# A change to a kernel

A Trainium2 kernel in raw Bass. Each change is traced through the code before it is run; then its result is given, and at the end why.

## The inputs

From the reference program:

~~~python
kernel_name = 'mk_gnn_resnorm_d2_gnn_r8_069c86'
~~~

The reference program's inputs, by name, type and shape:

~~~text
x: float32 [1250, 512]
src: int32 [21250]
dst: int32 [21250]
L0_gnn_W: float32 [512, 512]
L0_gnn_a: float32 [1024, 1]
L0_gnn_base_w: float32 [512, 512]
L0_gnn_spline_w: float32 [512, 512, 8]
L1_gnn_W1: float32 [512, 512]
L1_gnn_b1: float32 [512]
L1_gnn_W2: float32 [512, 512]
L1_gnn_b2: float32 [512]
L1_gnn_gamma: float32 [512]
L1_gnn_beta: float32 [512]
~~~

## The kernel

This version passes the check below. Parts that the changes do not touch are left out, as marked.

~~~python
import concourse.bass as bass
from concourse import mybir
from contextlib import ExitStack
F32 = mybir.dt.float32
R32 = mybir.dt.float32r
F16 = mybir.dt.float16
U16 = mybir.dt.uint16
I32 = mybir.dt.int32
ALU = mybir.AluOpType
ACT = mybir.ActivationFunctionType
AX = mybir.AxisListType
N = 1250
F = 512
P = 125
J = N // P
FT = F // 128
E = 21250
KC = E // P
CPB = KC // J
SLACK = 2
NB = 6
CH = 3
W = 418
NP = CH * W
EROWS = 85
EH = KC // EROWS
NS = 8
GRID_STEP = 2.0 / 5
GRID_0 = -3 * GRID_STEP - 1.0
SLOPE = 0.2
ABSENT = 1e30
EPS = 1e-5
HALF = J // 2
HW = HALF * P
STEPS = FT * (NS + 1)
IOTA = N + 2 * P
def at_least(eng, sem, value):
    if isinstance(value, int) and value <= 0:
        return
    eng.wait_ge(sem, value)
class CountingSemaphores:
    def __init__(self, sem, kind):
        self.onehot_ready = sem(kind + "_onehot_ready")
        self.chunks_summed = sem(kind + "_chunks_summed")
        self.block_taken = sem(kind + "_block_taken")
        self.turned = sem(kind + "_turned")
        self.turn_taken = sem(kind + "_turn_taken")
        self.masked = sem(kind + "_masked")
        self.max_ready = sem(kind + "_max_ready")
def pipeline(steps, *parts):
    for slot in range(-max(lead for lead, _ in parts), steps):
        for lead, part in parts:
            if 0 <= slot + lead < steps:
                part(slot + lead)
def gnn_kernel(nc, x, src, dst, W0, a0, base_w, spline_w, W1, b1, W2, b2, gamma, beta, out):
    ctx = ExitStack()
    with ctx:
        def keep(name, shape, dt):
            return ctx.enter_context(nc.sbuf_tensor(name, shape, dt))
        def region(name, size, *lives):
            made = []
            for life in lives:
                with ExitStack() as stack:
                    made += [stack.enter_context(nc.sbuf_tensor(*t)) for t in life]
            keep(name, [128, size // 4], F32)
            return made
        def sem(name):
            return ctx.enter_context(nc.semaphore(name))
        x_f = keep("x_f", [P, J, F], F32)
        crc = keep("crc", [P, J, NP], U16)
        ident = keep("ident", [128, 128], F32)
        ones = keep("ones", [128, 128], F32)
        ones_r = keep("ones_r", [128, 128], R32)
        ec = keep("ec", [P, 2, KC + 4], F32)
        st = keep("st", [P, 2, J], F32)
        wa = keep("wa", [128, 2, FT], F32)
        mx = keep("mx", [P, J], F32)
        mxb = keep("mxb", [P, J, J], F32)
        flag = keep("flag", [1, 1], I32)
        absent = keep("absent", [128, 1], F32)
        knot = keep("knot", [128, NS], F32)
        eps = keep("eps", [128, 1], F32)
        cols = keep("cols", [128, 4, FT], F32)
        stats = keep("stats", [P, J, 6], F32)
        mv = keep("mv", [P, J, 2], F32)
        rstd = keep("rstd", [P, J], F32)
        bstats = keep("bstats", [128, FT, CH, 6], F32)
        bmv = keep("bmv", [128, FT, 2], F32)
        bsc = keep("bsc", [128, FT, 2], F32)
        (oh_src, oh_dst, stage, iota, w_st,
         raw0, base0, raw1, base1, w1h, w1l, w2h, w2l) = region(
            "place_1", 36864,
            [("oh_src", [P, NB, NP], F16), ("oh_dst", [P, NB, 2 * P], F16), ("stage", [P, NP], F32),
             ("iota", [P, IOTA], F16), ("w_st", [128, FT, F], F32)],
            [("raw0", [128, FT, 1024], F32), ("base0", [128, FT, 128], F32),
             ("raw1", [128, FT, 1024], F32), ("base1", [128, FT, 128], F32)],
            [("w1h", [128, FT, F], R32), ("w1l", [128, FT, F], R32),
             ("w2h", [128, FT, F], R32), ("w2l", [128, FT, F], R32)])
        (dgn, ct, vb, ab, bb, sb_, w12, a1) = region(
            "place_2", 25088,
            [("dgn", [P, 2, J, P], F32)],
            [("ct", [P, J, NP], U16)],
            [("vb", [128, 2, HW], F32), ("ab", [128, 3, HW], F32), ("bb", [128, 2, HW], F32),
             ("sb_", [128, 3, HW], F32)],
            [("w12", [128, 2, FT, F], F32), ("a1", [128, FT, W], F32)])
        (pen, tm, t_b, wk, ph, pl, rden, wh, wl, bh, bl, a1h, a1l, ch, ch2, cl) = region(
            "place_3", 20096,
            [("pen", [P, J, P], F32), ("tm", [P, J, P], F32), ("t_b", [P, NP], F32)],
            [("wk", [P, 5, W], F32), ("ph", [P, 2, W], R32), ("pl", [P, 2, W], R32),
             ("rden", [128, W], F32)],
            [("wh", [128, 2, F], R32), ("wl", [128, 2, F], R32),
             ("bh", [128, 2, HW], R32), ("bl", [128, 2, HW], R32)],
            [("a1h", [128, FT, W], R32), ("a1l", [128, FT, W], R32),
             ("ch", [P, 2, W], R32), ("ch2", [P, W], R32), ("cl", [P, W], R32)])
        (s_b, zm_b, m_b, u_b, cb, hh, hl) = region(
            "place_4", 15072,
            [("s_b", [P, NP], F32), ("zm_b", [P, NP], F32), ("m_b", [P, NP], F32)],
            [("u_b", [128, 2, HW], F32), ("cb", [128, 3, HW], F32)],
            [("hh", [128, FT, W], R32), ("hl", [128, FT, W], R32)])
        (xh, xl, raw2, base2, raw3, base3, x1h, x1l) = region(
            "place_5", 40960,
            [("xh", [P, J, F], R32), ("xl", [P, J, F], R32)],
            [("raw2", [128, FT, 1024], F32), ("base2", [128, FT, 128], F32),
             ("raw3", [128, FT, 1024], F32), ("base3", [128, FT, 128], F32)],
            [("x1h", [P, J, F], R32), ("x1l", [P, J, F], R32)])
        (e_i, e_f, a_row, dga, junk, lob, hib, viol, agg, zt) = region(
            "place_6", 20096,
            [("e_i", [EROWS, 2, EH * P], I32), ("e_f", [EROWS, 2, EH * P], F32),
             ("a_row", [1, 2 * F], F32), ("dga", [128, 2, FT, 128], F32), ("junk", [128, 2, F], F32),
             ("lob", [P, KC + 18], F32), ("hib", [P, KC + 18], F32), ("viol", [P, KC + 2], F32)],
            [("agg", [128, FT, NP], F32)],
            [("zt", [128, FT, NP], F32)])
        raws = [raw0, raw1, raw2, raw3]
        bases = [base0, base1, base2, base3]
        ps = ctx.enter_context(nc.psum_tensor("ps", [128, 8, 512], F32))
        edges_in = sem("edges_in"); x_in = sem("x_in"); w_in = sem("w_in"); a_in = sem("a_in")
        cols_in = sem("cols_in"); raw_in = [sem(f"raw{i}_in") for i in range(FT)]; w12_in = sem("w12_in")
        consts = sem("consts"); consts_v = sem("consts_v"); edges_f = sem("edges_f"); edges_t = sem("edges_t")
        edges_ready = sem("edges_ready")
        a_wide = sem("a_wide"); wa_ready = sem("wa_ready"); dga_ready = sem("dga_ready")
        wa_wide = sem("wa_wide"); st_ready = sem("st_ready"); dgn_ready = sem("dgn_ready")
        st_wide = sem("st_wide"); st_rows = sem("st_rows"); viol_step = sem("viol_step")
        viol_sum = sem("viol_sum"); flag_ready = sem("flag_ready")
        x_hi_ready = sem("x_hi_ready"); x_lo_ready = sem("x_lo_ready")
        fast, slow = CountingSemaphores(sem, "fast"), CountingSemaphores(sem, "slow")
        mx_ready = sem("mx_ready"); zm_step = sem("zm_step"); zm_wide = sem("zm_wide")
        zm_row = sem("zm_row"); m_row = sem("m_row"); diag_added = sem("diag_added")
        low = sem("low"); leaky = sem("leaky"); shifted = sem("shifted"); exped = sem("exped")
        p_ready = sem("p_ready"); p_hi = sem("p_hi"); p_lo = sem("p_lo"); p_used = sem("p_used")
        den_step = sem("den_step"); rden_ready = sem("rden_ready"); agg_ready = sem("agg_ready")
        u_ready = sem("u_ready"); dist = sem("dist"); clipped = sem("clipped"); squared = sem("squared"); silu_ready = sem("silu_ready")
        cubed = sem("cubed"); basis = sem("basis"); basis_hi = sem("basis_hi"); basis_lo = sem("basis_lo")
        w_turned = sem("w_turned"); w_hi = sem("w_hi"); w_lo = sem("w_lo"); step_used = sem("step_used")
        added = sem("added"); ln_stat = sem("ln_stat"); ln_var = sem("ln_var"); ln_std = sem("ln_std")
        ln_rstd = sem("ln_rstd"); x1_ready = sem("x1_ready")
        x1_hi = sem("x1_hi"); x1_lo = sem("x1_lo"); mlp_hi = sem("mlp_hi"); mlp_lo = sem("mlp_lo")
        c_hi = sem("c_hi"); wide_hi = sem("wide_hi"); wide_lo = sem("wide_lo"); wide_used = sem("wide_used"); c_used = sem("c_used");
        h_hi = sem("h_hi"); h_lo = sem("h_lo"); m1_sum = sem("m1_sum"); a1_ready = sem("a1_ready")
        a1_hi = sem("a1_hi"); a1_lo = sem("a1_lo"); m2_sum = sem("m2_sum"); z_ready = sem("z_ready")
        bn_stat = sem("bn_stat"); bn_var = sem("bn_var"); bn_std = sem("bn_std"); bn_step = sem("bn_step")
        bn_ready = sem("bn_ready"); z_normed = sem("z_normed"); z_turned = sem("z_turned")
        out_stat = sem("out_stat"); out_var = sem("out_var"); out_std = sem("out_std"); out_rstd = sem("out_rstd")
        out_added = sem("out_added"); out_ready = sem("out_ready"); stored = sem("stored")
        PSW = [(3 * par, 3 * par + 3) for par in range(2)]
        def wide(par):
            return ps[0:P, PSW[par][0]:PSW[par][1], 0:W]
        def rows(t):
            return t.rearrange("p (c w) -> p c w", w=W)
        ROUNDS = ((0, 4), (4, 8), (8, J))
        def turn_block(pe, sems, b, r0, apart=1):
            at_least(pe, sems.block_taken, b + 1)
            for r, (lo, hi) in enumerate(ROUNDS):
                bank = 6 + (r0 + r) % 2
                at_least(pe, sems.turn_taken, 3 * b + r - apart)
                for n, rt in enumerate(range(lo, hi)):
                    last = pe.transpose(ps[0:P, bank, n * P:(n + 1) * P], stage[:, rt * P:(rt + 1) * P],
                                        ident[0:P, 0:P])
                last.then_inc(sems.turned, 1)
        def take_block(act, sems, b, summed, par):
            at_least(act, sems.chunks_summed, summed)
            at_least(act, sems.turned, 3 * b)
            act.activation(rows(stage[:, :]), wide(par), ACT.Copy)
            act.activation(ct[:, bass.ds(b, 1), :].rearrange("p o (c w) -> p (o c) w", w=W), wide(par),
                           ACT.Copy).then_inc(sems.block_taken, 1)
        def take_turned(act, sems, b, r0):
            for r, (lo, hi) in enumerate(ROUNDS):
                bank = 6 + (r0 + r) % 2
                at_least(act, sems.turned, 3 * b + r + 1)
                bankv = ps[0:P, bank, 0:(hi - lo) * P].rearrange("p (n c) -> p n c", c=P)
                act.activation(crc[:, lo:hi, bass.ds(b * P, P)], bankv, ACT.Copy)
                if r == 0:
                    at_least(act, sems.masked, b)
                act.activation(pen[:, lo:hi, :], bankv, ACT.Relu, bias=absent[0:P, :],
                               scale=-ABSENT).then_inc(sems.turn_taken, 1)
        def mask_block(pool, sems, b):
            at_least(pool, sems.turn_taken, 3 * (b + 1))
            at_least(pool, sems.max_ready, b)
            trow = t_b[:, bass.ds(b * P, P)].rearrange("p (o c) -> p o c", o=1).broadcast_to([P, J, P])
            pool.tensor_tensor(tm[:, :, :], trow, pen[:, :, :], ALU.subtract).then_inc(sems.masked, 1)
        def max_block(dve, sems, b):
            at_least(dve, sems.masked, b + 1)
            dve.tensor_reduce(mxb[:, :, bass.ds(b, 1)], tm[:, :, :], AX.X, ALU.max).then_inc(sems.max_ready, 1)
        def chunk_free(b, m):
            if m >= NB:
                return CPB * b + m - NB + 3
            if isinstance(b, int) and b == 0:
                return (0, 0, 0, 0, 1, 2)[m]
            before = (12, 13, 14, 15, 16, 11)[m]
            return CPB * (b - 1) + before + 3
        def each_pair(eng, body):
            body(0, True, False)
            with eng.Fori(1, J // 2 - 1) as i:
                body(i, False, False)
            body(J // 2 - 1, False, True)
        FIRST_SLOT = 4
        SUMMED = KC + SLACK
        def widths(c):
            return min(W, N - c * W)
        def chunk(c):
            return slice(c * W, (c + 1) * W)
        def diagonal(dve, diag, col, p, tiles):
            eye = ident[0:p, 0:p].rearrange("p (o c) -> p o c", o=1).broadcast_to([p, tiles, p])
            val = col.rearrange("p (t o) -> p t o", o=1).broadcast_to([p, tiles, p])
            return dve.tensor_tensor(diag, eye, val, ALU.mult)
        def layer_stats(dve, ready, stat, var, h):
            for j in range(h * HALF, (h + 1) * HALF):
                dve.wait_ge(ready, j + 1)
                dve.bn_stats(stats[:, j, :], x_f[:, j, :]).then_inc(stat, 1)
            for j in range(h * HALF, (h + 1) * HALF):
                dve.wait_ge(stat, j + 1)
                dve.bn_aggr(mv[:, j, :], stats[:, j, :]).then_inc(var, 1)
        def layer_std(act, var, std, h):
            act.wait_ge(var, (h + 1) * HALF)
            act.activation(rstd[:, h * HALF:(h + 1) * HALF], mv[:, h * HALF:(h + 1) * HALF, 1], ACT.Sqrt,
                           bias=eps[0:P, :]).then_inc(std, 1)
        def layer_scale(dve, std, step, ready, h):
            half = slice(h * HALF, (h + 1) * HALF)
            dve.wait_ge(std, h + 1)
            dve.reciprocal(rstd[:, half], rstd[:, half]).then_inc(step, 1)
            dve.wait_ge(step, h + 1)
            for j in range(h * HALF, (h + 1) * HALF):
                dve.tensor_scalar(x_f[:, j, :], x_f[:, j, :], mv[:, j, 0:1], rstd[:, j:j + 1],
                                  ALU.subtract, ALU.mult).then_inc(ready, 1)
        def spline(q):
            return q - q // (NS + 1) - 1
        def is_silu(q):
            return q % (NS + 1) == 0
        def each_block(eng, body):
            body(0)
            with eng.Fori(1, J) as b:
                body(b)
        block = ctx.enter_context(nc.Block())
        @block.sync
        def _(sp):
            for i, v in enumerate((src, dst)):
                sp.dma_start(e_i[:, i, :], v.rearrange("(q w) -> q w", w=EH * P)).then_inc(edges_in, 16)
# ... lines 257 to 265 left out
            def load_raw(it):
                sp.dma_start(raws[it][:, :, :], sw[:, :, it * 1024:(it + 1) * 1024]).then_inc(raw_in[it], 16)
                sp.dma_start(bases[it][:, :, :], bw[:, :, it * 128:(it + 1) * 128]).then_inc(raw_in[it], 16)
            sp.wait_ge(zm_row, 1)
            load_raw(0)
            load_raw(1)
            sp.wait_ge(p_used, CH * J)
            load_raw(2)
            load_raw(3)
# ... lines 275 to 284 left out
        def _(pool):
# ... lines 286 to 301 left out
            pool.iota(hib[:, 0:(J + 1) * CPB], [[P, J + 1], [0, CPB]], base=P, channel_multiplier=0,
                      allow_small_or_imprecise_dtypes=True)
            for c in range(NS):
                last = pool.memset(knot[:, c:c + 1], -float(c + 2))
            last.then_inc(consts, 1)
            pool.wait_ge(x_hi_ready, 1)
            pool.tensor_tensor(xl[:, :, :], x_f[:, :, :], xh[:, :, :].bitcast(F32), ALU.subtract)\
                .then_inc(x_lo_ready, 1)
            pool.wait_ge(st_rows, 2)
            def pair(i, first, last):
                for par in range(2):
                    mask_block(pool, fast, 2 * i + par)
# ... lines 314 to 316 left out
            with pool.If(general != 0):
                each_block(pool, lambda b: mask_block(pool, slow, b))
                pool.nop()
            def low_part(q):
                pool.wait_ge(p_hi, q + 1)
                at_least(pool, p_used, q - 1)
                pool.tensor_tensor(pl[:, q % 2, :], wk[:, q % 5, :], ph[:, q % 2, :].bitcast(F32),
                                   ALU.subtract).then_inc(p_lo, 1)
            pipeline(CH * J, (1, low_part))
            def basis_sum(q):
                if not is_silu(q):
                    pool.wait_ge(cubed, spline(q) + 1)
                    pool.tensor_tensor(sb_[:, q % 3, :], sb_[:, q % 3, :], bb[:, spline(q) % 2, :],
                                       ALU.add).then_inc(basis, 1)
            def basis_low(q):
                pool.wait_ge(basis_hi, q + 1)
                at_least(pool, step_used, q - 1)
                pool.tensor_tensor(bl[:, q % 2, :], sb_[:, q % 3, :], bh[:, q % 2, :].bitcast(F32),
                                   ALU.subtract).then_inc(basis_lo, 1)
            pool.wait_ge(agg_ready, CH * (FT + 1))
            pipeline(2 * STEPS, (1, basis_low), (2, basis_sum))
            def hidden_low(c, t):
                pool.wait_ge(a1_hi, c * FT + t + 1)
                at_least(pool, m2_sum, c)
                pool.tensor_tensor(a1l[:, t, :], a1[:, t, :], a1h[:, t, :].bitcast(F32),
                                   ALU.subtract).then_inc(a1_lo, 1)
            for j in range(J):
                pool.wait_ge(x1_hi, j + 1)
                pool.tensor_tensor(x1l[:, j, :], x_f[:, j, :], x1h[:, j, :].bitcast(F32),
                                   ALU.subtract).then_inc(x1_lo, 1)
            for c in range(CH):
                for t in range(FT):
                    hidden_low(c, t)
        @block.scalar
        def _(act):
            act.wait_ge(consts, 4)
            act.activation(ones_r[:, :], ones[:, :], ACT.Copy).then_inc(consts_v, 1)
            act.wait_ge(x_in, 16)
            act.activation(xh[:, :, :], x_f[:, :, :], ACT.Copy).then_inc(x_hi_ready, 1)
            for i, row in enumerate((s_b, t_b)):
                act.wait_ge(st_wide, i + 1)
                for c in range(CH):
                    last = act.activation(row[:, c * W:c * W + widths(c)], ps[0:P, 3 * i + c, 0:widths(c)], ACT.Copy)
                last.then_inc(st_rows, 1)
            def pair(i, first, last):
                for par in range(2):
                    b = 2 * i + par
                    if not (first and par == 0):
                        take_turned(act, fast, b - 1, 1 - par)
                    take_block(act, fast, b, CPB * (b + 1) + SLACK, par)
# ... lines 367 to 371 left out
                def general_block(b):
                    take_block(act, slow, b, KC * (b + 1), 0)
                    take_turned(act, slow, b, 0)
# ... lines 375 to 380 left out
            def high_part(q):
                act.wait_ge(p_ready, q + 1)
                at_least(act, p_used, q - 1)
                act.activation(ph[:, q % 2, :], wk[:, q % 5, :], ACT.Copy).then_inc(p_hi, 1)
            def exponential(q):
                act.wait_ge(shifted, q + 1)
                act.activation(wk[:, q % 5, :], wk[:, q % 5, :], ACT.Exp).then_inc(exped, 1)
            pipeline(CH * J, (1, high_part), (3, exponential))
            def distance(q):
                if not is_silu(q):
                    n = spline(q)
                    act.wait_ge(u_ready, n // NS + 1)
                    at_least(act, clipped, n - 1)
                    act.activation(vb[:, n % 2, :], u_b[:, n // NS % 2, :], ACT.Abs,
                                   bias=knot[:, n % NS:n % NS + 1]).then_inc(dist, 1)
            def square(q):
                at_least(act, basis_lo, q - 2)
                if is_silu(q):
                    g, it = q // STEPS, q % STEPS // (NS + 1)
                    act.activation(sb_[:, q % 3, :], agg[:, it, g * HW:(g + 1) * HW], ACT.Silu)\
                       .then_inc(silu_ready, 1)
                    return
                n = spline(q)
                act.wait_ge(clipped, n + 1)
                at_least(act, basis, n - 1)
                act.activation(sb_[:, q % 3, :], ab[:, n % 3, :], ACT.Square)
                act.activation(bb[:, n % 2, :], cb[:, n % 3, :], ACT.Square).then_inc(squared, 1)
            def weight_high(q):
                act.wait_ge(w_turned, q + 1)
                at_least(act, step_used, q - 1)
                act.activation(wh[:, q % 2, :], ps[:, 5 + q % 2, :], ACT.Copy).then_inc(w_hi, 1)
            def basis_high(q):
                if is_silu(q):
                    act.wait_ge(silu_ready, q // (NS + 1) + 1)
                else:
                    act.wait_ge(basis, spline(q) + 1)
                at_least(act, step_used, q - 1)
                act.activation(bh[:, q % 2, :], sb_[:, q % 3, :], ACT.Copy).then_inc(basis_hi, 1)
            Q = 2 * STEPS
            act.wait_ge(agg_ready, CH * (FT + 1))
            pipeline(Q, (1, basis_high), (1, weight_high), (3, square), (5, distance),
                     (0, lambda q: layer_std(act, ln_var, ln_std, 0) if q == STEPS + 10 else None))
            layer_std(act, ln_var, ln_std, 1)
            def count_high(q):
                at_least(act, c_used, q - 1)
                act.activation(ch[:, q % 2, :], crc[:, q % J, chunk(q // J)], ACT.Copy).then_inc(c_hi, 1)
            def h_high(c):
                for t in range(FT):
                    act.wait_ge(c_used, (c + 1) * J)
                    at_least(act, m1_sum, c * FT)
                    act.activation(hh[:, t, :], ps[:, t, 0:W], ACT.Copy).then_inc(h_hi, 1)
            def hidden(c, t):
                act.wait_ge(m1_sum, c * FT + t + 1)
                at_least(act, a1_lo, (c - 1) * FT + t + 1)
                at_least(act, m2_sum, c * FT)
                act.activation(a1[:, t, :], ps[:, 4 + t, 0:W], ACT.Relu, bias=cols[:, 0, t:t + 1]).then_inc(a1_ready, 1)
            def hidden_high(c, t):
                act.wait_ge(a1_ready, c * FT + t + 1)
                act.activation(a1h[:, t, :], a1[:, t, :], ACT.Copy).then_inc(a1_hi, 1)
            def take_z(c):
                for t in range(FT):
                    act.wait_ge(m2_sum, c * FT + t + 1)
                    act.activation(zt[:, t, chunk(c)], ps[:, 4 + t, 0:W], ACT.Identity,
                                   bias=cols[:, 1, t:t + 1]).then_inc(z_ready, 1)
            def wide_counts_high(c):
                with act.If(general != 0):
                    for j in range(J):
                        at_least(act, wide_used, c * J + j)
                        act.activation(ch2[:, :], crc[:, j, chunk(c)], ACT.Copy).then_inc(wide_hi, 1)
                    act.nop()
            act.wait_ge(cols_in, 64)
# ... lines 452 to 479 left out
            act.wait_ge(bn_var, FT)
            act.activation(bsc[:, :, 0], bmv[:, :, 1], ACT.Sqrt, bias=eps[:, :]).then_inc(bn_std, 1)
            act.wait_ge(bn_ready, 1)
            for t in range(2):
# ... lines 484 to 488 left out
        def _(dve):
# ... lines 490 to 503 left out
            dve.wait_ge(viol_step, 3)
            dve.tensor_reduce(viol[:, KC:KC + 1], viol[:, 0:KC], AX.X, ALU.max).then_inc(viol_step, 1)
            dve.wait_ge(w_in, 16)
            dve.wait_ge(a_wide, 1)
# ... lines 508 to 517 left out
            dve.wait_ge(viol_sum, 1)
            dve.tensor_scalar(flag[:, :], ps[0:1, 7, 500:501], 1.0, None, ALU.min).then_inc(flag_ready, 1)
            dve.wait_ge(wa_wide, 1)
            dve.wait_ge(x_in, 16)
# ... lines 522 to 531 left out
            def onehot(sems, k, slot, window, width):
                dve.tensor_scalar(oh_src[:, slot, :], iota[:, 0:NP], ec[:, 0, bass.ds(k, 1)], None, ALU.is_equal)
                dve.tensor_scalar(oh_dst[:, slot, 0:width], iota[:, bass.ds(window * P, width)],
                                  ec[:, 1, bass.ds(k, 1)], None, ALU.is_equal).then_inc(sems.onehot_ready, 1)
            for k in range(SLACK):
                onehot(fast, k, FIRST_SLOT + k, 0, P)
            def pair(i, first, last):
                for par in range(2):
                    b = 2 * i + par
                    for m in range(CPB):
                        at_least(dve, fast.chunks_summed, chunk_free(b, m))
                        onehot(fast, CPB * b + m + SLACK, m % NB, b, P if m < CPB - 2 * SLACK else 2 * P)
                        if m == 3 and not first:
                            max_block(dve, fast, b - 2)
# ... lines 546 to 551 left out
                def general_block(b):
                    at_least(dve, slow.chunks_summed, KC * b)
                    onehot(slow, 0, 0, b, P)
                    with dve.Fori(1, KC) as k:
                        dve.wait_ge(slow.chunks_summed, KC * b + k)
                        onehot(slow, k, 0, b, P)
                    max_block(dve, slow, b)
# ... lines 559 to 563 left out
            dve.wait_ge(fast.turn_taken, 3 * J)
            dve.tensor_reduce(mx[:, :], mxb[:, :, :], AX.X, ALU.max).then_inc(zm_step, 1)
            dve.wait_ge(zm_step, 1)
            dve.tensor_tensor(mx[:, :], mx[:, :], st[:, 0, :], ALU.add).then_inc(zm_step, 1)
            dve.wait_ge(zm_step, 2)
            diagonal(dve, tm[:, :, :], mx[:, :], P, J).then_inc(zm_step, 1)
            for rt in range(J):
                last = dve.tensor_tensor(crc[:, rt, rt * P:(rt + 1) * P], crc[:, rt, rt * P:(rt + 1) * P],
                                         ident[0:P, 0:P], ALU.add)
            last.then_inc(diag_added, 1)
            dve.wait_ge(zm_row, 1)
            dve.scalar_tensor_tensor(m_b[:, :], zm_b[:, :], SLOPE, zm_b[:, :], ALU.mult, ALU.max).then_inc(m_row, 1)
            def lower(q):
                at_least(dve, p_lo, q - 4)
                dve.scalar_tensor_tensor(wk[:, q % 5, :], s_b[:, chunk(q // J)], st[:, 1, q % J:q % J + 1],
                                         zm_b[:, chunk(q // J)], ALU.add, ALU.min).then_inc(low, 1)
            def leak(q):
                dve.wait_ge(low, q + 1)
                dve.scalar_tensor_tensor(wk[:, q % 5, :], wk[:, q % 5, :], SLOPE, wk[:, q % 5, :],
                                         ALU.mult, ALU.max).then_inc(leaky, 1)
            def shift(q):
                dve.wait_ge(leaky, q + 1)
                dve.tensor_tensor(wk[:, q % 5, :], wk[:, q % 5, :], m_b[:, chunk(q // J)],
                                  ALU.subtract).then_inc(shifted, 1)
            def weigh(q):
                dve.wait_ge(exped, q + 1)
                dve.tensor_tensor(wk[:, q % 5, :], wk[:, q % 5, :], ct[:, q % J, chunk(q // J)],
                                  ALU.mult).then_inc(p_ready, 1)
            def normalise(c):
                dve.wait_ge(p_used, (c + 1) * J)
                dve.tensor_scalar(rden[:, :], ps[:, FT, 0:W], 0.5, None, ALU.max).then_inc(agg_ready, 1)
                dve.wait_ge(agg_ready, c * (FT + 1) + 1)
                dve.reciprocal(rden[:, :], rden[:, :]).then_inc(rden_ready, 1)
                dve.wait_ge(rden_ready, c + 1)
                for t in range(FT):
                    dve.tensor_tensor(agg[:, t, chunk(c)], ps[:, t, 0:W], rden[:, :], ALU.mult)\
                       .then_inc(agg_ready, 1)
            dve.wait_ge(m_row, 1)
            pipeline(CH * J, (3, shift), (4, lower), (2, weigh), (4, leak),
                     (-1, lambda q: normalise(q // J) if q % J == J - 1 and q // J < CH - 1 else None))
            normalise(CH - 1)
            def position(n):
                at_least(dve, dist, NS * (n - 1))
                g, it = n // FT, n % FT
                dve.tensor_scalar(u_b[:, n % 2, :], agg[:, it, g * HW:(g + 1) * HW], 1.0 / GRID_STEP,
                                  -GRID_0 / GRID_STEP, ALU.mult, ALU.add).then_inc(u_ready, 1)
            def clip(q):
                if not is_silu(q):
                    n = spline(q)
                    dve.wait_ge(dist, n + 1)
                    at_least(dve, cubed, n - 2)
                    dve.tensor_scalar(ab[:, n % 3, :], vb[:, n % 2, :], 2.0, 0.0, ALU.subtract, ALU.min)
                    dve.tensor_scalar(cb[:, n % 3, :], vb[:, n % 2, :], 1.0, 0.0, ALU.subtract, ALU.min)\
                       .then_inc(clipped, 1)
            def cube(q):
                if not is_silu(q):
                    n = spline(q)
                    dve.wait_ge(squared, n + 1)
                    dve.scalar_tensor_tensor(sb_[:, q % 3, :], sb_[:, q % 3, :], -1.0 / 6, ab[:, n % 3, :],
                                             ALU.mult, ALU.mult)
                    dve.scalar_tensor_tensor(bb[:, n % 2, :], bb[:, n % 2, :], 4.0 / 6, cb[:, n % 3, :],
                                             ALU.mult, ALU.mult).then_inc(cubed, 1)
            def weight_low(q):
                dve.wait_ge(w_hi, q + 1)
                dve.tensor_tensor(wl[:, q % 2, :], ps[:, 5 + q % 2, :], wh[:, q % 2, :].bitcast(F32),
                                  ALU.subtract).then_inc(w_lo, 1)
            def add_x(g):
                dve.wait_ge(step_used, (g + 1) * STEPS)
                for n in range(HALF):
                    j = g * HALF + n
                    dve.tensor_tensor(x_f[:, j, :], ps[0:P, n, :], x_f[:, j, :], ALU.add).then_inc(added, 1)
            Q = 2 * STEPS
            dve.wait_ge(agg_ready, CH * (FT + 1))
            def first_half(q):
                if q == STEPS - 1:
                    add_x(0)
                if q == STEPS + 5:
                    layer_stats(dve, added, ln_stat, ln_var, 0)
                if q == STEPS + 12:
                    layer_scale(dve, ln_std, ln_rstd, x1_ready, 0)
            pipeline(Q, (2, cube), (4, clip), (1, weight_low),
                     (6, lambda q: position(q // (NS + 1)) if q % (NS + 1) == 0 else None), (0, first_half))
            add_x(1)
            layer_stats(dve, added, ln_stat, ln_var, 1)
            layer_scale(dve, ln_std, ln_rstd, x1_ready, 1)
            for i, (hi, lo) in enumerate(((w1h, w1l), (w2h, w2l))):
                dve.wait_ge(mlp_hi, i + 1)
                dve.tensor_tensor(lo[:, :, :], w12[:, i, :, :], hi[:, :, :].bitcast(F32), ALU.subtract)\
                   .then_inc(mlp_lo, 1)
            def batch_stats(c):
                for t in range(FT):
                    dve.wait_ge(z_ready, c * FT + t + 1)
                    dve.bn_stats(bstats[:, t, c, :], zt[:, t, c * W:c * W + widths(c)]).then_inc(bn_stat, 1)
            for c in range(CH):
                with dve.If(general != 0):
                    for j in range(J):
                        dve.wait_ge(wide_hi, c * J + j + 1)
                        at_least(dve, wide_used, c * J + j)
                        dve.tensor_tensor(cl[:, :], crc[:, j, chunk(c)], ch2[:, :].bitcast(F32),
                                          ALU.subtract).then_inc(wide_lo, 1)
                    dve.nop()
# ... lines 665 to 668 left out
                if c:
                    batch_stats(c - 1)
            batch_stats(CH - 1)
            dve.wait_ge(bn_stat, CH * FT)
            for t in range(FT):
                dve.bn_aggr(bmv[:, t, :], bstats[:, t, :, :]).then_inc(bn_var, 1)
            dve.wait_ge(bn_std, 1)
            dve.reciprocal(bsc[:, :, 0], bsc[:, :, 0]).then_inc(bn_step, 1)
            dve.wait_ge(bn_step, 1)
            dve.tensor_tensor(bsc[:, :, 0], bsc[:, :, 0], cols[:, 2, :], ALU.mult).then_inc(bn_step, 1)
            dve.wait_ge(bn_step, 2)
            dve.tensor_tensor(bmv[:, :, 0], bmv[:, :, 0], bsc[:, :, 0], ALU.mult).then_inc(bn_step, 1)
            dve.wait_ge(bn_step, 3)
            dve.tensor_tensor(bsc[:, :, 1], cols[:, 3, :], bmv[:, :, 0], ALU.subtract).then_inc(bn_ready, 1)
            dve.wait_ge(bn_ready, 1)
            for t in range(2, FT):
                dve.tensor_scalar(zt[:, t, 0:N], zt[:, t, 0:N], bsc[:, t, 0:1], bsc[:, t, 1:2],
                                  ALU.mult, ALU.add).then_inc(z_normed, 1)
            for h in range(2):
                for n in range(HALF):
# ... lines 689 to 695 left out
        def _(pe):
# ... lines 697 to 717 left out
            def spread(diag, bank):
                for c in range(CH):
                    last = pe.matmul(ps[0:P, bank + c, 0:widths(c)], ones[0:P, 0:P],
                                     diag[:, c * W:c * W + widths(c)], start=True, stop=True)
                return last
# ... lines 723 to 725 left out
            def count(slot, off, par, start, stop):
                for c in range(CH):
                    last = pe.matmul(ps[0:P, 3 * par + c, 0:W], oh_dst[:, slot, off:off + P],
                                     oh_src[:, slot, chunk(c)], start=start, stop=stop)
                return last
            pe.wait_ge(st_rows, 2)
            for k in range(SLACK):
                pe.wait_ge(fast.onehot_ready, k + 1)
                count(FIRST_SLOT + k, 0, 0, k == 0, False).then_inc(fast.chunks_summed, 1)
            def pair(i, first, last):
                for par in range(2):
                    b = 2 * i + par
                    for m in range(CPB):
# ... lines 739 to 744 left out
                        op.then_inc(fast.chunks_summed, 1)
                        if m == 5 and not (first and par == 0):
                            turn_block(pe, fast, b - 1, 1 - par)
            each_pair(pe, pair)
# ... lines 749 to 751 left out
            with pe.If(general != 0):
                pe.wait_ge(fast.block_taken, J)
                pe.wait_ge(fast.turn_taken, 3 * J)
                def general_block(b):
                    at_least(pe, slow.block_taken, b)
                    pe.wait_ge(slow.onehot_ready, KC * b + 1)
                    count(0, 0, 0, True, False).then_inc(slow.chunks_summed, 1)
                    with pe.Fori(1, KC - 1) as k:
                        pe.wait_ge(slow.onehot_ready, KC * b + k + 1)
                        count(0, 0, 0, False, False).then_inc(slow.chunks_summed, 1)
                    pe.wait_ge(slow.onehot_ready, KC * (b + 1))
                    count(0, 0, 0, False, True).then_inc(slow.chunks_summed, 1)
                    turn_block(pe, slow, b, 0, 0)
                each_block(pe, general_block)
                pe.nop()
            pe.wait_ge(zm_step, 3)
            spread(tm[:, :, :].rearrange("p j c -> p (j c)"), 0).then_inc(zm_wide, 1)
            pe.wait_ge(x_lo_ready, 1)
            pe.wait_ge(consts_v, 1)
            pe.wait_ge(zm_row, 1)
            for q in range(CH * J):
                c, j = q // J, q % J
                pe.wait_ge(p_lo, q + 1)
                start, stop = j == 0, j == J - 1
                for t in range(FT):
                    if start and c:
                        pe.wait_ge(agg_ready, (c - 1) * (FT + 1) + t + 2)
                    o, part = ps[:, t, 0:W], slice(t * 128, (t + 1) * 128)
                    pe.matmul(o, xh[:, j, part], ph[:, q % 2, :], start=start, stop=False)
                    pe.matmul(o, xh[:, j, part], pl[:, q % 2, :], start=False, stop=False)
                    pe.matmul(o, xl[:, j, part], ph[:, q % 2, :], start=False, stop=stop)
                pe.matmul(ps[:, FT, 0:W], ones_r[0:P, :], ph[:, q % 2, :], start=start, stop=False)
                pe.matmul(ps[:, FT, 0:W], ones_r[0:P, :], pl[:, q % 2, :], start=False, stop=stop)\
                  .then_inc(p_used, 1)
            def turn_weight(q):
                it, c = q % STEPS // (NS + 1), q % (NS + 1) - 1
                at_least(pe, w_lo, q - 1)
                pe.wait_ge(raw_in[it], 32)
                for ot in range(FT):
                    if c >= 0:
                        w = raws[it][:, ot, :].rearrange("p (i c) -> p c i", c=NS)[:, c, :]
                    else:
                        w = bases[it][:, ot, :]
                    last = pe.transpose(ps[:, 5 + q % 2, ot * 128:(ot + 1) * 128], w, ident[:, :])
                last.then_inc(w_turned, 1)
            Q = 2 * STEPS
            pe.wait_ge(agg_ready, CH * (FT + 1))
            turn_weight(0)
            for q in range(Q):
                if q + 1 < Q:
                    turn_weight(q + 1)
                pe.wait_ge(w_lo, q + 1)
                pe.wait_ge(basis_lo, q + 1)
                start, stop = q % STEPS == 0, q % STEPS == STEPS - 1
                for n in range(HALF):
                    if start and q:
                        pe.wait_ge(added, n + 1)
                    o, part = ps[0:P, n, :], slice(n * P, (n + 1) * P)
                    pe.matmul(o, bh[:, q % 2, part], wh[:, q % 2, :], start=start, stop=False)
                    pe.matmul(o, bh[:, q % 2, part], wl[:, q % 2, :], start=False, stop=False)
                    last = pe.matmul(o, bl[:, q % 2, part], wh[:, q % 2, :], start=False, stop=stop)
                last.then_inc(step_used, 1)
            def wide_counts(c):
                with pe.If(general != 0):
                    for j in range(J):
                        pe.wait_ge(wide_lo, c * J + j + 1)
                        for t in range(FT):
                            last = pe.matmul(ps[:, t, 0:W], x1h[:, j, t * 128:(t + 1) * 128], cl[:, :],
                                             start=False, stop=False)
                        last.then_inc(wide_used, 1)
                    pe.nop()
            def aggregate(c):
                for j in range(J):
# ... lines 825 to 829 left out
                    for t in range(FT):
                        if j == 0:
                            at_least(pe, h_lo, (c - 1) * FT + t + 1)
                            if c == 0 and t == 0:
                                pe.wait_ge(added, J)
                        o, part = ps[:, t, 0:W], slice(t * 128, (t + 1) * 128)
                        pe.matmul(o, x1h[:, j, part], ch[:, q % 2, :], start=j == 0, stop=False)
                        last = pe.matmul(o, x1l[:, j, part], ch[:, q % 2, :], start=False, stop=j == J - 1)
                    last.then_inc(c_used, 1)
            def layer(c, w_high, w_low, in_high, in_low, in_ready, taken, summed):
                for o_t in range(FT):
                    taken(o_t)
                    o = ps[:, 4 + o_t, 0:W]
                    for t in range(FT):
                        if o_t == 0:
                            pe.wait_ge(in_ready, c * FT + t + 1)
                        part = slice(o_t * 128, (o_t + 1) * 128)
                        pe.matmul(o, w_high[:, t, part], in_high[:, t, :], start=t == 0, stop=False)
                        pe.matmul(o, w_high[:, t, part], in_low[:, t, :], start=False, stop=False)
                        last = pe.matmul(o, w_low[:, t, part], in_high[:, t, :], start=False, stop=t == FT - 1)
                    last.then_inc(summed, 1)
            def hidden_layer(c):
                layer(c, w1h, w1l, hh, hl, h_lo,
                      lambda t: at_least(pe, z_ready, (c - 1) * FT + t + 1), m1_sum)
            def output_layer(c):
                layer(c, w2h, w2l, a1h, a1l, a1_lo,
                      lambda t: at_least(pe, a1_ready, c * FT + t + 1), m2_sum)
# ... lines 857 to 872 left out
_INS = ["x", "src", "dst", "L0_gnn_W", "L0_gnn_a", "L0_gnn_base_w", "L0_gnn_spline_w", "L1_gnn_W1", "L1_gnn_b1",
        "L1_gnn_W2", "L1_gnn_b2", "L1_gnn_gamma", "L1_gnn_beta"]
def kernel(**inputs):
# ... lines 876 to 881 left out
    for name in _INS:
        a = _np.ascontiguousarray(inputs[name])
        arrays[f"in_{name}"] = a
        args.append(nc.dram_tensor(f"in_{name}", a.shape, _mybir.dt.from_np(a.dtype), kind="ExternalInput").ap())
    args.append(nc.dram_tensor("out_0", (N, F), _mybir.dt.float32, kind="ExternalOutput").ap())
# ... lines 887 to 890 left out
~~~

## The check

Each version is built for the chip and then run in the instruction-level simulator with its race detector on. The run must end, and the outputs must be finite and agree with the reference within bounds. A version can fail by a data race, a semaphore race, a deadlock, NaN or inf, wrong values, a read of memory that it has not written, or a refusal by the build. The simulator fills memory that was never written with NaN and refuses most reads of bytes that still belong to an earlier tile. The race detector takes semaphore waits and drains, with what follows from them, as order. Queue order serves between TensorE's matmuls and transposes, except in the row-tile case below; on another engine it does not order a compute instruction's write after an earlier compute instruction's read, whatever the distance. It also counts as data races, when nothing orders them, two engines on one PSUM bank and 32-partition quadrant, reads included; two matmuls from different row tiles of one tiling mode into one bank and quadrant; and two Pool instructions in which different Q7 cores both read or both write the same 16 partitions, the cores being counted from each operand's start partition. A wait on an engine's compute instruction covers its earlier compute instructions. Most reads of SBUF or PSUM bytes last written under another tensor's name are refused, padding included.

## Change 1, to the kernel above

~~~diff
--- before.py
+++ after.py
@@ -80,6 +80,8 @@
         absent = keep("absent", [128, 1], F32)
         knot = keep("knot", [128, NS], F32)
         eps = keep("eps", [128, 1], F32)
+        rden = keep("rden", [128, W], F32)
+        spare = keep("spare", [128, 1], F32)
         cols = keep("cols", [128, 4, FT], F32)
         stats = keep("stats", [P, J, 6], F32)
         mv = keep("mv", [P, J, 2], F32)
@@ -103,11 +105,10 @@
             [("vb", [128, 2, HW], F32), ("ab", [128, 3, HW], F32), ("bb", [128, 2, HW], F32),
              ("sb_", [128, 3, HW], F32)],
             [("w12", [128, 2, FT, F], F32), ("a1", [128, FT, W], F32)])
-        (pen, tm, t_b, wk, ph, pl, rden, wh, wl, bh, bl, a1h, a1l, ch, ch2, cl) = region(
+        (pen, tm, t_b, wk, ph, pl, wh, wl, bh, bl, a1h, a1l, ch, ch2, cl) = region(
             "place_3", 20096,
             [("pen", [P, J, P], F32), ("tm", [P, J, P], F32), ("t_b", [P, NP], F32)],
-            [("wk", [P, 5, W], F32), ("ph", [P, 2, W], R32), ("pl", [P, 2, W], R32),
-             ("rden", [128, W], F32)],
+            [("wk", [P, 5, W], F32), ("ph", [P, 2, W], R32), ("pl", [P, 2, W], R32)],
             [("wh", [128, 2, F], R32), ("wl", [128, 2, F], R32),
              ("bh", [128, 2, HW], R32), ("bl", [128, 2, HW], R32)],
             [("a1h", [128, FT, W], R32), ("a1l", [128, FT, W], R32),
@@ -147,7 +148,7 @@
         zm_row = sem("zm_row"); m_row = sem("m_row"); diag_added = sem("diag_added")
         low = sem("low"); leaky = sem("leaky"); shifted = sem("shifted"); exped = sem("exped")
         p_ready = sem("p_ready"); p_hi = sem("p_hi"); p_lo = sem("p_lo"); p_used = sem("p_used")
-        den_step = sem("den_step"); rden_ready = sem("rden_ready"); agg_ready = sem("agg_ready")
+        den_step = sem("den_step"); rden_ready = sem("rden_ready"); den_sum = sem("den_sum"); agg_ready = sem("agg_ready")
         u_ready = sem("u_ready"); dist = sem("dist"); clipped = sem("clipped"); squared = sem("squared"); silu_ready = sem("silu_ready")
         cubed = sem("cubed"); basis = sem("basis"); basis_hi = sem("basis_hi"); basis_lo = sem("basis_lo")
         w_turned = sem("w_turned"); w_hi = sem("w_hi"); w_lo = sem("w_lo"); step_used = sem("step_used")
@@ -241,6 +242,8 @@
             for j in range(h * HALF, (h + 1) * HALF):
                 dve.tensor_scalar(x_f[:, j, :], x_f[:, j, :], mv[:, j, 0:1], rstd[:, j:j + 1],
                                   ALU.subtract, ALU.mult).then_inc(ready, 1)
+        def skip_first(part):
+            return lambda q: part(q) if q else None
         def spline(q):
             return q - q // (NS + 1) - 1
         def is_silu(q):
@@ -333,7 +336,6 @@
                 at_least(pool, step_used, q - 1)
                 pool.tensor_tensor(bl[:, q % 2, :], sb_[:, q % 3, :], bh[:, q % 2, :].bitcast(F32),
                                    ALU.subtract).then_inc(basis_lo, 1)
-            pool.wait_ge(agg_ready, CH * (FT + 1))
             pipeline(2 * STEPS, (1, basis_low), (2, basis_sum))
             def hidden_low(c, t):
                 pool.wait_ge(a1_hi, c * FT + t + 1)
@@ -417,8 +419,15 @@
                 at_least(act, step_used, q - 1)
                 act.activation(bh[:, q % 2, :], sb_[:, q % 3, :], ACT.Copy).then_inc(basis_hi, 1)
             Q = 2 * STEPS
-            act.wait_ge(agg_ready, CH * (FT + 1))
-            pipeline(Q, (1, basis_high), (1, weight_high), (3, square), (5, distance),
+            act.activation(spare[:, :], eps[:, :], ACT.Silu)
+            act.wait_ge(p_used, CH * J)
+            act.wait_ge(p_lo, CH * J)
+            weight_high(0)
+            act.wait_ge(agg_ready, (CH - 1) * (FT + 1) + 2)
+            square(0)
+            basis_high(0)
+            pipeline(Q, (1, skip_first(basis_high)), (1, skip_first(weight_high)), (3, skip_first(square)),
+                     (5, distance),
                      (0, lambda q: layer_std(act, ln_var, ln_std, 0) if q == STEPS + 10 else None))
             layer_std(act, ln_var, ln_std, 1)
             def count_high(q):
@@ -589,24 +598,27 @@
                 dve.wait_ge(exped, q + 1)
                 dve.tensor_tensor(wk[:, q % 5, :], wk[:, q % 5, :], ct[:, q % J, chunk(q // J)],
                                   ALU.mult).then_inc(p_ready, 1)
-            def normalise(c):
-                dve.wait_ge(p_used, (c + 1) * J)
-                dve.tensor_scalar(rden[:, :], ps[:, FT, 0:W], 0.5, None, ALU.max).then_inc(agg_ready, 1)
-                dve.wait_ge(agg_ready, c * (FT + 1) + 1)
-                dve.reciprocal(rden[:, :], rden[:, :]).then_inc(rden_ready, 1)
-                dve.wait_ge(rden_ready, c + 1)
-                for t in range(FT):
-                    dve.tensor_tensor(agg[:, t, chunk(c)], ps[:, t, 0:W], rden[:, :], ALU.mult)\
-                       .then_inc(agg_ready, 1)
-            dve.wait_ge(m_row, 1)
-            pipeline(CH * J, (3, shift), (4, lower), (2, weigh), (4, leak),
-                     (-1, lambda q: normalise(q // J) if q % J == J - 1 and q // J < CH - 1 else None))
-            normalise(CH - 1)
             def position(n):
                 at_least(dve, dist, NS * (n - 1))
                 g, it = n // FT, n % FT
                 dve.tensor_scalar(u_b[:, n % 2, :], agg[:, it, g * HW:(g + 1) * HW], 1.0 / GRID_STEP,
                                   -GRID_0 / GRID_STEP, ALU.mult, ALU.add).then_inc(u_ready, 1)
+            def normalise(c):
+                dve.wait_ge(den_sum, c + 1)
+                dve.tensor_scalar(rden[:, :], ps[:, FT, 0:W], 0.5, None, ALU.max).then_inc(agg_ready, 1)
+                dve.wait_ge(agg_ready, c * (FT + 1) + 1)
+                dve.reciprocal(rden[:, :], rden[:, :]).then_inc(rden_ready, 1)
+                dve.wait_ge(rden_ready, c + 1)
+                dve.wait_ge(p_used, (c + 1) * J)
+                for t in range(FT):
+                    dve.tensor_tensor(agg[:, t, chunk(c)], ps[:, t, 0:W], rden[:, :], ALU.mult)\
+                       .then_inc(agg_ready, 1)
+                    if t == 0 and c == CH - 1:
+                        position(0)
+            dve.wait_ge(m_row, 1)
+            pipeline(CH * J, (3, shift), (4, lower), (2, weigh), (4, leak),
+                     (-1, lambda q: normalise(q // J) if q % J == J - 1 and q // J < CH - 1 else None))
+            normalise(CH - 1)
             def clip(q):
                 if not is_silu(q):
                     n = spline(q)
@@ -633,7 +645,7 @@
                     j = g * HALF + n
                     dve.tensor_tensor(x_f[:, j, :], ps[0:P, n, :], x_f[:, j, :], ALU.add).then_inc(added, 1)
             Q = 2 * STEPS
-            dve.wait_ge(agg_ready, CH * (FT + 1))
+            weight_low(0)
             def first_half(q):
                 if q == STEPS - 1:
                     add_x(0)
@@ -641,8 +653,8 @@
                     layer_stats(dve, added, ln_stat, ln_var, 0)
                 if q == STEPS + 12:
                     layer_scale(dve, ln_std, ln_rstd, x1_ready, 0)
-            pipeline(Q, (2, cube), (4, clip), (1, weight_low),
-                     (6, lambda q: position(q // (NS + 1)) if q % (NS + 1) == 0 else None), (0, first_half))
+            pipeline(Q, (2, cube), (4, clip), (1, skip_first(weight_low)),
+                     (6, lambda q: position(q // (NS + 1)) if q and q % (NS + 1) == 0 else None), (0, first_half))
             add_x(1)
             layer_stats(dve, added, ln_stat, ln_var, 1)
             layer_scale(dve, ln_std, ln_rstd, x1_ready, 1)
@@ -773,16 +785,20 @@
                 c, j = q // J, q % J
                 pe.wait_ge(p_lo, q + 1)
                 start, stop = j == 0, j == J - 1
+                if start and c:
+                    pe.wait_ge(agg_ready, (c - 1) * (FT + 1) + 1)
+                pe.matmul(ps[:, FT, 0:W], ones_r[0:P, :], ph[:, q % 2, :], start=start, stop=False)
+                last = pe.matmul(ps[:, FT, 0:W], ones_r[0:P, :], pl[:, q % 2, :], start=False, stop=stop)
+                if stop:
+                    last.then_inc(den_sum, 1)
                 for t in range(FT):
                     if start and c:
                         pe.wait_ge(agg_ready, (c - 1) * (FT + 1) + t + 2)
                     o, part = ps[:, t, 0:W], slice(t * 128, (t + 1) * 128)
                     pe.matmul(o, xh[:, j, part], ph[:, q % 2, :], start=start, stop=False)
                     pe.matmul(o, xh[:, j, part], pl[:, q % 2, :], start=False, stop=False)
-                    pe.matmul(o, xl[:, j, part], ph[:, q % 2, :], start=False, stop=stop)
-                pe.matmul(ps[:, FT, 0:W], ones_r[0:P, :], ph[:, q % 2, :], start=start, stop=False)
-                pe.matmul(ps[:, FT, 0:W], ones_r[0:P, :], pl[:, q % 2, :], start=False, stop=stop)\
-                  .then_inc(p_used, 1)
+                    last = pe.matmul(o, xl[:, j, part], ph[:, q % 2, :], start=False, stop=stop)
+                last.then_inc(p_used, 1)
             def turn_weight(q):
                 it, c = q % STEPS // (NS + 1), q % (NS + 1) - 1
                 at_least(pe, w_lo, q - 1)
@@ -795,7 +811,6 @@
                     last = pe.transpose(ps[:, 5 + q % 2, ot * 128:(ot + 1) * 128], w, ident[:, :])
                 last.then_inc(w_turned, 1)
             Q = 2 * STEPS
-            pe.wait_ge(agg_ready, CH * (FT + 1))
             turn_weight(0)
             for q in range(Q):
                 if q + 1 < Q:
@@ -804,6 +819,8 @@
                 pe.wait_ge(basis_lo, q + 1)
                 start, stop = q % STEPS == 0, q % STEPS == STEPS - 1
                 for n in range(HALF):
+                    if q == 0:
+                        pe.wait_ge(agg_ready, CH * (FT + 1) if n < FT else (CH - 1) * (FT + 1) + 1)
                     if start and q:
                         pe.wait_ge(added, n + 1)
                     o, part = ps[0:P, n, :], slice(n * P, (n + 1) * P)
~~~

### Trace

1. The diff, in order:
 - `rden` leaves place_3 and becomes its own [128, 418] tile. `spare` [128, 1] and semaphore `den_sum` are new, and so is the wrapper `skip_first`.
 - Pool drops `wait_ge(agg_ready, 15)`.
 - Activation drops the same wait. It adds a Silu into `spare`, waits on `p_used` 30, `p_lo` 30 and `agg_ready` 12, and issues step 0 (`weight_high`, `square`, `basis_high`) early.
 - DVE: `normalise` waits on `den_sum` first and on `p_used` later, and `position(0)` sits inside the last `normalise`. `weight_low(0)` replaces a wait.
 - PE: denominator matmuls (bank 4) move ahead of the four feature banks, `p_used` moves to the last feature matmul, and the `agg_ready` wait moves into q == 0.

2. Space. Kept tiles before: x_f 20480, crc 25080, three 512-byte squares 1536, ec 1392, the other small ones 1372; sum 49860. Regions: 36864+25088+20096+15072+40960+20096 = 158176. Together 208036; adding 1672 + 4 gives 209712. The Trainium skill's SBUF page gives about 208 KiB usable. About 3,100 bytes remain, and rounding about twenty small tiles to 32 bytes costs a few hundred. It fits.

3. Place_3 bytes, before starts are rounded up to 32 bytes. wk slots are 1672 each: 0..8360; ph 8360..11704; pl 11704..15048. The next life, also before rounding: wh 0..4096, wl 4096..8192, bh 8192..13192, bl 13192..18192. Does the early `weight_high(0)` write wh[0] over live wk slots 0 and 1? Activation first takes `act.wait_ge(p_used, CH * J)` and `act.wait_ge(p_lo, CH * J)`. p_lo 30 is Pool's final read of wk. It follows p_hi 30, p_ready 30 and exped 30, so the DVE and Activation uses are done. p_used 30 now rides on `last`, the t = 3 matmul with xl; a wait on it covers the earlier PE reads of ph and pl. Closed by those two waits.

4. `basis_high(0)` writes bh[0] at 8192..10692, over wk slot 4's tail and ph. The same two waits precede it. `basis_low(0)` on Pool writes bl[0] over pl with its agg_ready wait gone. Its `pool.wait_ge(basis_hi, q + 1)` follows Activation's wait on p_used 30, so PE is finished with pl. The former rden bytes at 15048 are no longer used by rden, so bl[0]'s end at 15692 (both before rounding) meets no denominator read.

5. `weight_low(0)` writes wl[0] at 4096..6144, over wk slots 2 and 3. DVE has waited on p_used 30 inside `normalise(2)`, and PE took p_lo 30 before that. It then waits on w_hi 1, so wh[0] is written.

6. Place_2. `square(0)` writes sb_[0] at byte 17568 over ct. The last ct read is `weigh(29)`, which increments p_ready, and p_lo 30 comes after it. `distance(1)` writes vb over ct on the same engine after the same wait. `clip(1)` writes ab after dist 1, hence after the same chain.

7. Place_4. `position(0)` writes u_b[0], bytes 0..2500, over s_b. DVE's own `lower` calls, up to `lower(29)`, read s_b, and queue order does not serve there. `leak(29)` holds `dve.wait_ge(low, q + 1)` with 30, which completes those reads. cb covers zm_b and m_b: m_b's last reader is `shift(29)`, covered by `weigh(29)`'s wait on exped 30. Fine.

8. What does `position(0)` read? `agg[:, 0, 0:625]`, columns of chunk 0 (0..418) and chunk 1 (418..836). In `normalise(2)` DVE waited on agg_ready 2*5+1 = 11: five increments from each of chunks 0 and 1, plus the new clamp. Both chunks are complete, so this read on the same engine is ordered by a semaphore. `square(0)` waits on 12 and reads the same columns. `position(1..3)` and `square(9, 18, 27)` also stay within 0..625.

9. The second half, n = 4 and q = 36, reads columns 625..1250 and so chunk 2 for every t, needing count 15. PE waits on `agg_ready` 15 before its first n = 0 matmul and so before step_used 1. Activation reaches `square(36)` at slot 33 after earlier `basis_high` calls that waited on step_used. DVE reaches `position(4)` at slot 30, after `weight_low(31)` waited on w_hi 32, itself behind step_used 30. Order holds through both chains.

10. Denominator loop. At q = 0 bank 4 is started first; its earlier count readers were released by block_taken long before. At q = 9 `den_sum` becomes 1 and p_used 10. DVE clamps bank 4 (agg_ready 1), takes the reciprocal, waits on p_used 10, then reads banks 0..3. At q = 10 PE waits on agg_ready (1-1)*5+1 = 1 before restarting bank 4, then on 2, 3, 4, 5 for banks 0..3. At q = 20 the values are 6, then 7..10. While DVE reads bank 4, PE writes other banks only.

11. rden reuse: `normalise(1)` overwrites rden, read by chunk 0's four products. Is that ordered? den_sum 2 comes from q = 19, after q = 10 waited on agg_ready 5, the last product. So `dve.wait_ge(den_sum, c + 1)` closes it. The clamp-to-reciprocal and reciprocal-to-product waits remain.

12. PSUM on the new path. `turn_weight(0)` writes bank 5 and `turn_weight(1)` bank 6 while DVE may read banks 0..4. Those are different banks. Bank 5's old reader was take_block, bank 6's take_turned; both are Activation work issued before `high_part`, so PE's p_lo 30 wait covers them. First use as output: n = 0..3 wait on agg_ready 15, while n = 4 writes bank 4 after the 11 that marks the clamp. PE has already passed 15 there. Activation reads bank 5, then increments w_hi, and only then does DVE read bank 5.

13. Waiting cycles. `normalise(0)` runs at slot 10, after `weigh(12)`, so q = 9 can reach PE. At the end, DVE's `normalise(2)` needs only PE. PE's `turn_weight(0)` needs raw0, loaded after zm_row. Activation needs w_turned 1, then agg_ready 12. `basis_high(0)` needs silu_ready 1 from `square(0)` just before it. DVE's `weight_low(0)` needs w_hi 1. Pool's basis_low needs basis_hi 1. PE then gets w_lo 1 and basis_lo 1. Each is produced without the waiter. `skip_first` and `if q and ...` drop exactly the calls already made, so counts stay the same.

14. The Silu on `spare` reads `eps`. Its memset is in lines left out, but Activation has passed consts 4 and is far downstream of Pool and DVE by p_used-era waits; the same eps is later a bias. `spare` is only written. Silu is already used by `square`. raw2 and raw3 still load over xh and xl after p_used 30, which covers all PE reads.

15. Weighing up: no fault stands. The riskiest new access is `position(0)` inside the last `normalise`, reading agg before chunk 2 is finished and overwriting s_b. It is closed by `dve.wait_ge(agg_ready, c * (FT + 1) + 1)` at 11 and by the low 30 wait in `leak`. The expected result is a pass; the remaining doubt is in unseen lines and the 3 KiB of space.

Verdict before the run: it passes the check (chance of passing: 88 in 100).

### Result

The version passed the check.

## Why change 1 passed

A near version failed with a data race:

~~~text
RaceCondition: Single-core race (core 0)
WRITE(bl) without proper synchronization with prior op READ(rden) which is DVE instruction #575, but this WRITE is only synchronized with DVE instructions through #571.
Prior Instruction I-3573 : DVE TensorTensor out=[dt.float32@agg_set+4598:[[5016, 128], [1, 418]]] in=[dt.float32@ps_set+1536:[[4096, 128], [1, 418]], dt.float32@rden_set:[[418, 128], [1, 418]]] op=AluOpType.mult  update:S[agg_ready]++1
Current Instruction I-280 :  PL TensorTensor wait:S[basis_hi]>=1 out=[dt.float32r@bl_set:[[1250, 128], [1, 625]]] in=[dt.float32@sb__set:[[1875, 128], [1, 625]], dt.float32@bh_set:[[1250, 128], [1, 625]]] op=AluOpType.subtract  update:S[basis_lo]++1
~~~

From that version to this one:

~~~diff
--- before.py
+++ after.py
@@ -81,4 +81,5 @@
         knot = keep("knot", [128, NS], F32)
         eps = keep("eps", [128, 1], F32)
+        rden = keep("rden", [128, W], F32)
         spare = keep("spare", [128, 1], F32)
         cols = keep("cols", [128, 4, FT], F32)
@@ -105,9 +106,8 @@
              ("sb_", [128, 3, HW], F32)],
             [("w12", [128, 2, FT, F], F32), ("a1", [128, FT, W], F32)])
-        (pen, tm, t_b, wk, ph, pl, rden, wh, wl, bh, bl, a1h, a1l, ch, ch2, cl) = region(
+        (pen, tm, t_b, wk, ph, pl, wh, wl, bh, bl, a1h, a1l, ch, ch2, cl) = region(
             "place_3", 20096,
             [("pen", [P, J, P], F32), ("tm", [P, J, P], F32), ("t_b", [P, NP], F32)],
-            [("wk", [P, 5, W], F32), ("ph", [P, 2, W], R32), ("pl", [P, 2, W], R32),
-             ("rden", [128, W], F32)],
+            [("wk", [P, 5, W], F32), ("ph", [P, 2, W], R32), ("pl", [P, 2, W], R32)],
             [("wh", [128, 2, F], R32), ("wl", [128, 2, F], R32),
              ("bh", [128, 2, HW], R32), ("bl", [128, 2, HW], R32)],
~~~

The early start lets Pool write `bl[0]` while DVE is still forming the last `agg` products. `basis_low(0)` waits on `basis_hi` 1. Behind that stands Activation's `act.wait_ge(agg_ready, (CH - 1) * (FT + 1) + 2)`, which is 12 and covers the t = 0 product of chunk 2. Products 13 to 15 still read `rden`.

Before rounding to 32 bytes, `bl` takes bytes 13192..18192 of place_3, and `bl[0]` ends at 15692. In the near version `rden` began at 15048 before rounding, after `pl`, so about 600 bytes per partition overlapped. The message names that pair: the write of `bl` against DVE #575. Its output `agg_set+4598` is 3*1254 + 836, the t = 3 product of chunk 2. Cover through #571 fits the t = 0 product (likely).

The lines that differ are `rden = keep("rden", [128, W], F32)` and the shortened place_3 list. `rden` now shares bytes with no `bl`, so Pool needs no wait for those reads. Before the change, `pool.wait_ge(agg_ready, CH * (FT + 1))`, 15, protected them.

The deciding rule is the check's own: semaphore waits and drains, with what follows from them, count as order. Nothing ordered Pool's write after DVE's later reads. The SBUF page's roughly 208 KiB usable leaves room: printed tiles sum to 209712 bytes before rounding.

On a chip. No chip run of this version is shown, and a pass in the simulator leaves that open.

The trace in hindsight. The forecast was right. Step 4 decided it: "The former rden bytes at 15048 are no longer used by rden", with `bl[0]` ending at 15692, both before rounding. That is the pair in the near version's message. Step 11 closes the reuse of `rden` between chunks.

Step 7 is false in "cb covers zm_b and m_b". `cb` is bytes 5024..12524 and `m_b` is 10048..15064, so only the first 2476 bytes of `m_b` are covered. Its conclusion stands.

Step 15 ranked `position(0)` riskiest; the break a run shows was `bl[0]` against `rden`.

The pass settles the space doubt in step 2, whose rounding was a guess, and the `eps` write in step 14, which rested on left-out lines.

To carry over. When a change removes an engine's wait so that it starts earlier, list every tile whose bytes its first write reuses, and check that the remaining wait chain reaches the last reader of each, or that the tile no longer shares those bytes.
